# A change to a kernel

A Trainium2 kernel in raw Bass. Each change is traced through the code before it is run; then its result is given, and at the end why.

## The inputs

The reference program's inputs, by name, type and shape:

~~~text
L0_attn_x: float32 [4, 1024, 256]
L0_attn_in_proj_w: float32 [2176, 256]
L0_attn_conv_w: float32 [1024, 1, 4]
L0_attn_conv_b: float32 [1024]
L0_attn_A_param: float32 [16, 64, 64]
L0_attn_ln_w: float32 [1024]
L0_attn_ln_b: float32 [1024]
L0_attn_out_proj_w: float32 [256, 1024]
L0_ffn_router_weight: float32 [16, 256]
L0_ffn_e_bias: float32 [16]
L0_ffn_gate_w: float32 [16, 128, 256]
L0_ffn_up_w: float32 [16, 128, 256]
L0_ffn_down_w: float32 [16, 256, 128]
L0_ffn_sh_gate_w: float32 [256, 256]
L0_ffn_sh_up_w: float32 [256, 256]
L0_ffn_sh_down_w: float32 [256, 256]
~~~

## The kernel

This version passes the check below. Parts that the changes do not touch are left out, as marked.

~~~python
from contextlib import ExitStack
import concourse.bass as bass
from concourse import mybir
P = 128
D = 256
KT = D // P
TOK = 4096
TILE = 512
SUB = TILE // P
NT = TOK // TILE
E = 16
SH = 2
# ... lines 13 to 15 left out
NB = TOK // P
# ... lines 17 to 19 left out
GB = [SUB * n for n in GT]
GMAX = max(GB)
NP = NB // 2
PAIR0 = [2 * t for t in TILE0]
RP = [(4 * n + E) // 4 * 2 for n in GB]
XG_OF = (0, 1, 0)
# ... lines 26 to 31 stand in the diff
PER = 6
WORDS = [(2 * n + PER - 1) // PER for n in RP]
LOGITS = ((0, 0), (1, 0), (0, 2 * P))
ROUND = 8388608.0
# ... lines 36 to 41 left out
HALF = P // 2
# ... lines 43 to 55 left out
def pairs_of_tiles(eng, body):
    for par in range(2):
        body(par, par)
    with eng.Fori(1, NT // 2 - 1) as i:
        for par in range(2):
            body(i * 2 + par, par)
    for par in range(2):
        body(NT - 2 + par, par)
def more(t, ahead):
    return not isinstance(t, int) or t + ahead < NT
def combine_at(g, b):
    return (12 if g == 0 else 4) + 8 * b // 5
def ffn_events():
# ... lines 69 to 78 left out
    for g in range(NG):
        for i in range(RP[g]):
            yield "routed", (g, i)
    for r in (2, 3, 12, 13, 14, 15, 10, 11):
        yield "shared", r
UNITS_OF = {"route": 0, "both": SH, "shared": SH, "routed": 1}
EVENTS = list(ffn_events())
OUTPUTS = [(kind, n) for kind, n in EVENTS if kind != "route"]
def ffn_block(nc, ctx, whole, consts, label, src, dst, scratch, w, shared_sems, nth):
    ident, upper, ones_m = consts["ident"], consts["upper"], consts["ones"]
    def sb(name, shape, dt=F32):
        return ctx.enter_context(nc.sbuf_tensor(f"{label}_{name}", shape, dt))
# ... lines 91 to 103 left out
    wd = sb("wd", [P, NU, D])
    wr = sb("wr", [P, KT, E])
    xn = sb("xn", [P, NB, D])
    xin = sb("xin", [P, NT, SUB, D])
    xq = sb("xq", [P, XQ, SUB, D])
    gbuf = sb("gbuf", [P, GBUF, 4, D])
    yo = sb("yo", [P, YO, TILE])
    xT = sb("xT", [P, 2, TILE])
    sg = sb("sg", [P, 2, 2 * P])
    h = sb("h", [P, 2, 2 * P])
    hT = sb("hT", [P, 4, 2 * P])
    blank = gbuf[:, 0]
# ... lines 116 to 121 stand in the diff
    rstd = sb("rstd", [P, NT, SUB])
    nbias = sb("nbias", [P, NT, SUB])
    score_of = [sb("score0", [P, GMAX * E]), sb("score1", [P, GMAX * E])]
    sc_of = sb("sc", [P, GMAX * E])
# ... lines 126 to 151 left out
    small_in = sem("small_in")
# ... lines 153 to 155 left out
    x_in = sems("x_in", NT)
    q_in = sems("q_in", XQ)
    var_ready = sem("var_ready")
    rstd_ready = sem("rstd_ready")
    nbias_ready = sem("nbias_ready")
    xn_ready = sem("xn_ready")
    xT_in_psum = sem("xT_in_psum")
# ... lines 163 to 185 left out
    stored = sem("stored")
    chain = sem("chain")
    xg = [scratch["xg"][XG_OF[g]] for g in range(NG)]
# ... lines 189 to 193 left out
    at_event = {e: k for k, e in enumerate(EVENTS)}
# ... lines 195 to 198 left out
    EARLY = {(g + 1, i): t for g, i, t in EARLY if i < RP[g + 1]}
    AT_END = [t for t in (4, 1, 6, 5, 7) if t not in EARLY.values()]
    ROUTES = [(k, n) for k, (kind, n) in enumerate(EVENTS) if kind in ("route", "both")]
    COUNT_AT = [("both", 4), ("shared", 0), ("routed", (0, 5))]
    PACK_AT = [("both", 6), ("routed", (0, 1)), ("routed", (0, 9))]
# ... lines 204 to 206 left out
    def routed_before(g):
        return sum(RP[0:g])
    def quad_no(g, q):
        return routed_before(g) // 2 + q
# ... lines 211 to 222 left out
    def routed_units(j):
        return sum(kind == "routed" for kind, _, _, _ in UNITS[0:j])
# ... lines 225 to 231 left out
    def _(sp):
# ... lines 233 to 236 left out
        def fill(g):
            for q in range(RP[g] // 2):
                sp.dma_start(xg_v[g][q], blank).then_inc(filled[g], 16)
        def load_quad(g, q):
# ... lines 241 to 243 left out
            if load >= XQ:
                old = load - XQ
                og = max(i for i in range(NG) if quad_no(i, 0) <= old)
                sp.wait_ge(xT_in_psum, at_event["routed", (og, 2 * (old - quad_no(og, 0)) + 1)] + 1)
            sp.dma_start(xq[:, load % XQ], xg_v[g][q]).then_inc(q_in[load % XQ], 16)
        def store_y(g, i):
            n = routed_before(g) + i
# ... lines 251 to 253 left out
        def store_tile(t):
# ... lines 255 to 257 left out
            sp.dma_start(dst_v[t], xin[:, t]).then_inc(stored, 16)
        sp.dma_start(wr[:], w["router"]).then_inc(small_in, 16)
        sp.dma_start(bias[:], w["e_bias"].partition_broadcast(P)).then_inc(small_in, 16)
        for t in range(NT):
            sp.dma_start(xin[:, t], src_v[t]).then_inc(x_in[t], 16)
# ... lines 263 to 270 left out
        for q in range(XQ):
            load_quad(0, q)
        for g in range(2):
            for i in range(RP[g]):
                store_y(g, i)
                if i % 2 == 0:
                    if XQ + i // 2 < RP[g] // 2:
                        load_quad(g, XQ + i // 2)
                    else:
                        load_quad(g + 1, XQ + i // 2 - RP[g] // 2)
                if (g, i) in EARLY:
                    store_tile(EARLY[g, i])
        for i in range(RP[2]):
            store_y(2, i)
            if i % 2 == 0 and XQ + i // 2 < RP[2] // 2:
                load_quad(2, XQ + i // 2)
# ... lines 287 to 290 left out
        sp.wait_ge(stored, 16 * NT)
    @block.gpsimd
    def _(pool):
        G = nc.gpsimd
        pool.wait_ge(consts["ready"], consts["count"])
        G.memset(half_neg[:], -0.5).then_inc(init_done, 1)
# ... lines 297 to 301 left out
        for g in range(NG):
            G.memset(seg[g][:, :, 0:1], 0.0).then_inc(init_done, 1)
        pool.wait_ge(init_done, 1 + 2 * NG + fresh)
# ... lines 305 to 311 stand in the diff
                                     oob_is_err=False).then_inc(scattered[g], 16)
        def scatter_group(g):
            pool.wait_ge(rows_ready, g + 1)
# ... lines 315 to 321 stand in the diff
                    rstd_of(5 + b)
        def gather_group(g):
            upto = routed_before(g + 1)
            for s in range(YO):
                pool.wait_ge(yo_stored[s], 16 * len(range(s, upto, YO)))
            for b in range(GB[g]):
# ... lines 328 to 333 stand in the diff
                                         bounds_check=2 * RP[g] * P - 1,
                                         oob_is_err=False).then_inc(gathered[n % GBUF], 16)
        for t in range(6):
# ... lines 337 to 344 left out
    def _(act):
        A = nc.scalar
        def normalize(t):
            act.wait_ge(x_in[t], 16)
            act.wait_ge(nbias_ready, t + 1)
            for s in range(SUB):
                A.activation(xn[:, t * SUB + s, :], xin[:, t, s, :], ACT.Identity, bias=nbias[:, t, s:s + 1],
                             scale=rstd[:, t, s:s + 1]).then_inc(xn_ready, 1)
        def take_xT(k):
            act.wait_ge(xT_in_psum, k + 1)
# ... lines 355 to 362 left out
        def silu(j):
            act.wait_ge(gu_ready, j + 1)
            if UNITS[j][0] == "routed":
# ... lines 366 to 369 left out
        def take_y(g, i, yy):
            n = routed_before(g) + i
# ... lines 372 to 379 left out
        for k, (kind, n) in enumerate(EVENTS):
# ... lines 381 to 391 left out
            for u in range(UNITS_OF[kind]):
                silu(j)
                if done_at(j) and done_at(j)[0] == "routed":
# ... lines 395 to 397 left out
    def _(dve):
        V = nc.vector
# ... lines 400 to 407 left out
        def statistics(t):
            new_chain()
            dve.wait_ge(x_in[t], 16)
            for s in range(SUB):
                link(V.bn_stats(bn[:, s, :], xin[:, t, s, :]))
            for s in range(SUB):
                link(V.bn_aggr(mv[:, t, s, :], bn[:, s, :]))
            V.tensor_scalar(var[:, t], mv[:, t, :, 1], LN_EPS, None, ALU.add).then_inc(var_ready, 1)
        def shift_of(t):
            dve.wait_ge(rstd_ready, t + 1)
# ... lines 418 to 425 left out
        def route_group_sums(g):
# ... lines 427 to 430 left out
            link(V.tensor_tensor(by_block(sc_of, g, E), by_block(score_of[g % 2], g, E),
                                 bias[:].unsqueeze(1).broadcast_to([P, GB[g], E]), ALU.add))
# ... lines 433 to 438 left out
            link(V.tensor_tensor(gsum, top1, mid1, ALU.add))
        def route_group_ranks(g):
# ... lines 441 to 443 left out
            link(V.tensor_copy(grank, later[:].unsqueeze(1).broadcast_to([P, GB[g], GROUPS])))
            for d in range(1, GROUPS):
                m = GROUPS - d
                link(V.tensor_tensor(beats[:, :, 0:m], gsum[:, :, 0:m], gsum[:, :, d:], ALU.is_ge))
                link(V.tensor_tensor(grank[:, :, d:], grank[:, :, d:], beats[:, :, 0:m], ALU.add))
# ... lines 449 to 451 left out
            link(V.copy_predicated(seek[:, :, 0:E].rearrange("p s (g c) -> p s g c", c=EPG),
                                   gmask.unsqueeze(3).broadcast_to([P, GB[g], GROUPS, EPG]), by_group(sc_of, g)))
# ... lines 454 to 469 left out
        def place_bases(g):
# ... lines 471 to 475 left out
            link(V.tensor_tensor_scan(run.rearrange("p e s -> p (e s)"), seg[g][:].rearrange("p e s -> p (e s)"),
                                      tot.rearrange("p e s -> p (e s)"), 0.0, ALU.mult, ALU.add))
# ... lines 478 to 485 left out
        def place_rows(g):
            new_chain()
            run = run_of[:, 0:E * GB[g]].rearrange("p (e s) -> p s e", e=E)
            slot, s8, n = by_block(sc_of, g, E), by_block(s8_of, g, 8), 4 * GB[g]
# ... lines 490 to 512 left out
        def route_weights(g):
# ... lines 514 to 520 left out
            V.tensor_tensor(wt, wt, tsum.unsqueeze(2).broadcast_to([P, GB[g], E]), ALU.mult).then_inc(weights_ready, 1)
            dve.wait_ge(weights_ready, g + 1)
        def order_weights(g, ks):
            new_chain()
            same, slot, s8 = by_block(tot_of, g, E), by_block(sc_of, g, E), by_block(s8_of, g, 8)
# ... lines 526 to 540 left out
        def take_part(r, yy):
# ... lines 542 to 545 left out
            V.scalar_tensor_tensor(out=part, in0=y_ps[:, yy % 2], scalar=0.5, in1=part,
                                   op0=ALU.mult, op1=ALU.add).then_inc(part_out, 1)
        def combine(g, b):
# ... lines 549 to 553 left out
            dve.wait_ge(gathered[n % GBUF], 64 * (nth * NB // GBUF + n // GBUF + 1))
# ... lines 555 to 583 left out
        dve.wait_ge(small_in, 32)
# ... lines 585 to 654 left out
    def _(pe):
        T = nc.tensor
        def turn_x(k):
            kind, n = EVENTS[k]
            if kind == "routed":
                load = quad_no(n[0], n[1] // 2)
                pe.wait_ge(q_in[load % XQ], 16 * (load // XQ + 1))
                of = [xq[:, load % XQ, 2 * (n[1] % 2) + s, :] for s in range(2)]
            else:
                pe.wait_ge(xn_ready, SUB * (n // 2 + 1))
                of = [xn[:, 2 * n + s, :] for s in range(2)]
# ... lines 666 to 670 left out
            for s in range(2):
                for d in range(KT):
                    c = (2 * d + s) * P
                    last = T.transpose(xT_ps[:, k % 2, c:c + P], of[s][:, d * P:(d + 1) * P], ident[:])
            last.then_inc(xT_in_psum, 1)
# ... lines 676 to 690 left out
        def weight(of, e):
            if isinstance(e, int):
                return of[:, e, :]
            return of[:, bass.ds(e + SH, 1), :].rearrange("p o c -> p (o c)")
        def gate_up(j, k, experts):
            pe.wait_ge(xT_ready, k + 1)
            if j >= 2 and UNITS[j - 2][0] != "routed":
                pe.wait_ge(hT_done[j % 2], j // 2)
            if UNITS[j][0] == "routed":
# ... lines 700 to 717 left out
        def down(j, yy, experts):
            pe.wait_ge(hT_done[j % 2], j // 2 + 1)
            if UNITS[j][0] != "routed":
                pe.wait_ge(hT_done[(j - 1) % 2], (j - 1) // 2 + 1)
            if yy >= 2:
                if OUTPUTS[yy - 2][0] == "routed":
                    pe.wait_ge(y_out, outputs_before(("routed",), yy - 1))
# ... lines 725 to 727 left out
            units = [j] if kind == "routed" else [j - 1, j]
            for s in range(2):
                for i in units:
                    last = T.matmul(y_ps[:, yy % 2, s * D:(s + 1) * D], hT[:, i % 4, s * P:(s + 1) * P],
                                    weight(wd, experts[i][s]), start=(i == units[0]), stop=(i == units[-1]))
            last.then_inc(y_in_psum, 1)
        def count(g, k):
# ... lines 735 to 737 left out
            T.matmul(xT_ps[:, k % 2, n:2 * n], ones_m[:], m, start=True, stop=True).then_inc(counts_in_psum, 1)
# ... lines 739 to 745 left out
        pe.wait_ge(small_in, 32)
# ... lines 747 to 749 left out
        for k, (kind, n) in enumerate(EVENTS):
# ... lines 751 to 756 left out
            if kind == "routed" and n == (0, 0):
                for piece in range(1, len(PIECES_W)):
                    pe.wait_ge(w_in[piece], 32)
            for u in range(UNITS_OF[kind]):
                if j == 0:
                    pe.wait_ge(w_in[0], 32)
                if kind == "routed":
# ... lines 764 to 772 left out
                if kind == "routed" and (2 * n[1] + 2) % PER == 0 and n[1] + 1 < RP[n[0]]:
# ... lines 774 to 776 left out
                if j >= 1 and UNITS[j - 1][0] == "routed":
# ... lines 778 to 785 left out
def attn_block(nc, ctx, whole, consts, label, src, dst, scratch, w, used):
    ident = consts["ident"]
    def sb(name, shape, dt=F32):
        return ctx.enter_context(nc.sbuf_tensor(f"{label}_{name}", shape, dt))
# ... lines 790 to 794 left out
    xu_ps = psum("xu_ps", [P, 2, TILE])
# ... lines 796 to 800 left out
    wout = sb("wout", [P, CT, 2, D], F32R)
    taps = sb("taps", [P, CT, TAPS])
    vecs = sb("vecs", [P, 3, CT])
    bias_out = sb("bias_out", [P, D])
    rate = sb("rate", [P, 1])
    tab = sb("tab", [P, 4, P])
    chunk_decay = sb("chunk_decay", [P, 1])
    causal = sb("causal", [P, P], I32)
    flag_f = sb("flag_f", [P, 2])
# ... lines 810 to 816 stand in the diff
    rstd = sb("rstd", [P, SUB])
    xT_hi = sb("xT_hi", [P, 2, KT, TILE], F32R)
    xT_lo = sb("xT_lo", [P, 2, KT, TILE], F32R)
    bc = sb("bc", [P, 2, TILE])
# ... lines 821 to 845 left out
    yvar = sb("yvar", [P, 1])
    yrstd = sb("yrstd", [P, 1])
    yneg = sb("yneg", [P, 1])
# ... lines 849 to 862 stand in the diff
        yn_in_psum ynT_hi_ready ynT_lo_ready out_in_psum out_added u_in_psum S_ready S_hi_ready S_lo_ready
        res_in res_biased stored chain pchain flag_sum flag_ready bias_in_psum
        gx_out gbc_out gbc_in gx_in gh_ready pair_done gchain""".split()
    s = {n: sem(n) for n in names}
    def after(eng, name, count):
        if not isinstance(count, int) or count > 0:
            eng.wait_ge(s[name], count)
    def settle(eng):
        eng.wait_ge(s["init_p"], INIT_P)
# ... lines 872 to 878 left out
    wout_raw = stage[:, KT * NCOL:KT * NCOL + CT * D].rearrange("p (c d) -> p c d", c=CT)
# ... lines 880 to 882 left out
    block = ctx.enter_context(nc.Block())
    @block.sync
    def _(sp):
# ... lines 886 to 896 stand in the diff
        sp.dma_start(rate[0:HALF, :], w["A"][0, :].rearrange("(n o) -> n o", o=1)).then_inc(s["rate_in"], 16)
        sp.dma_start(rate[HALF:P, :], w["A"][0, :].rearrange("(n o) -> n o", o=1)).then_inc(s["rate_in"], 16)
        sp.dma_start(win_raw[1], w["in_proj"][:, :, PIECES[1][0]:PIECES[1][1]]).then_inc(s["w_in1"], 16)
        sp.dma_start(taps[:], w["conv_w"]).then_inc(s["small_in"], 16)
        for i, name in enumerate(("conv_b", "ln_w", "ln_b")):
            sp.dma_start(vecs[:, i, :], w[name]).then_inc(s["small_in"], 16)
        sp.dma_start(ga[:], w["A_pairs"]).then_inc(s["ga_in"], 16)
        sp.dma_start(S[:, 0:CT * NST].rearrange("p (j n) -> p j n", n=NST),
                     w["A"].rearrange("(j p) n -> p j n", p=P)).then_inc(s["a_in"], 16)
        sp.dma_start(sz[:, 0:NST], w["A"][0, :].partition_broadcast(P)).then_inc(s["a_in"], 16)
        sp.dma_start(wout_raw, w["out_proj"]).then_inc(s["w_out"], 16)
        for semaphore in used:
# ... lines 909 to 912 left out
        def tile_of(v, t):
            if isinstance(t, int):
                return v[:, t * SUB:(t + 1) * SUB, :]
            return v[:, bass.ds(sp.snap(t * SUB), SUB), :]
        def keep_bc(t, par):
            settle(sp)
            with sp.If(general == 1):
# ... lines 920 to 935 stand in the diff
            for q in range(SUB):
                if isinstance(t, int):
                    chunks, kept, sent = SUB * t + q + 1, 16 * (t + 1), 16 * (SUB * t + q + 1)
# ... lines 939 to 942 left out
                with sp.If(general == 1):
# ... lines 944 to 949 left out
                    with sp.Fori(0, PAIRS) as pair:
                        for c in range(2):
                            if c == 0:
                                sp.wait_ge(s["gx_out"], sent)
                            sp.dma_start(gx[c * HALF:(c + 1) * HALF, :],
                                         xg[bass.ds(pair * 2 + c, 1), :].broadcast_to([HALF, P])).then_inc(s["gx_in"], 16)
                        sp.wait_ge(s["pair_done"], 1)
# ... lines 957 to 968 stand in the diff
    def _(pool):
        links = [0]
        def link(ins):
# ... lines 972 to 977 left out
        G = nc.gpsimd
        made = [0]
        def make(ins):
            made[0] += 1
            ins.then_inc(s["init_p"], 1)
            pool.wait_ge(s["init_p"], made[0])
# ... lines 984 to 995 left out
        make(G.memset(half_neg[:], -0.5))
        make(G.memset(zeros[:], 0.0))
        make(G.memset(upper_twice[:], 0.0))
        make(G.affine_select(out=upper_twice[:].rearrange("p (i n) -> p i n", i=2),
                             in_=upper_twice[:].rearrange("p (i n) -> p i n", i=2), compare_op=ALU.not_equal, fill=1.0,
                             base=-HALF, pattern=[[0, 2], [-1, HALF]], channel_multiplier=1))
# ... lines 1002 to 1004 left out
        make(G.affine_select(out=causal[:], in_=causal[:], compare_op=ALU.is_ge, fill=0, base=0, pattern=[[1, P]],
                             channel_multiplier=-1))
        make(G.affine_select(out=pick[:, 0:1], in_=ones[:, 0:1], compare_op=ALU.is_ge, fill=0.0, base=HALF - 1,
                             pattern=[[0, 1]], channel_multiplier=-1))
        make(G.affine_select(out=pick[:, 1:2], in_=ones[:, 0:1], compare_op=ALU.is_ge, fill=0.0, base=-HALF,
                             pattern=[[0, 1]], channel_multiplier=1))
        def rstd_of(t):
            pool.wait_ge(s["var_ready"], t + 1)
            G.tensor_tensor(rstd[:], var[:], half_neg[:], ALU.pow).then_inc(s["rstd_ready"], 1)
        def scale_bc(t, par, parts=range(4)):
            pool.wait_ge(s["bc_copied"], 2 * (t + 1))
            for i in parts:
                k, n = ((0, P), (1, P), (0, HALF), (1, HALF))[i]
                to = g[0:n, i, :] if i < 3 else c_twice[0:HALF, par, :]
                G.tensor_tensor(to.rearrange("p (q t) -> p q t", q=SUB),
                                bc[0:n, k, :].rearrange("p (q t) -> p q t", q=SUB),
                                tab[0:n, i, :].unsqueeze(1).broadcast_to([n, SUB, P]), ALU.mult).then_inc(s["g_ready"], 1)
# ... lines 1022 to 1027 stand in the diff
            pool.wait_ge(s["raw_ready"], CT * t + j + 1)
            after(pool, "tap0_ready", CT * t + j)
            before = raw[:, j % 2, 0:TAPS - 1]
            end = raw[:, j % 2, TILE:TILE + TAPS - 1]
            if par == 0:
                link(G.tensor_tensor(carry[:, j, :], end, zeros[:], ALU.add))
                link(G.memset(before, 0.0))
            else:
                link(G.tensor_tensor(before, carry[:, j, :], zeros[:], ALU.add))
                link(G.tensor_copy(carry[:, j, :], end))
            if isinstance(t, int) and t == 0 and j % 2:
# ... lines 1039 to 1041 left out
            G.tensor_tensor(xs[:, par, j, :], xs[:, par, j, :], tap0[:], ALU.add).then_inc(s["tap0_ready"], 1)
        pool.wait_ge(s["init_a"], 1)
        G.tensor_scalar(rate[:], rate[:], -1.0, -MAX_RATE, ALU.mult, ALU.max).then_inc(s["rate_ready"], 1)
        rstd_of(0)
        a, b = SPLIT[0]
        pool.wait_ge(s["w_hi"], 2)
        G.tensor_tensor(win_lo[:, :, a:b], win_raw[1][:, :, 0:b - a], win_hi[:, :, a:b].bitcast(F32), ALU.subtract).then_inc(s["w_lo"], 1)
        rstd_of(1)
        pool.wait_ge(s["init_a"], 4)
        pool.wait_ge(s["small_in"], 64)
        pool.wait_ge(s["w_lo_v"], 2)
        for j in range(CT):
            first_tap(0, 0, j)
            if 1 <= j <= 4:
                scale_bc(0, 0, (j - 1,))
        rest_of_m(0, 0)
# ... lines 1058 to 1073 stand in the diff
                    pool.wait_ge(s["S_hi_ready"], c + 1)
                    G.tensor_tensor(S_split[0:HALF], S[0:HALF], S_split[0:HALF].bitcast(F32), ALU.subtract).then_inc(s["S_lo_ready"], 1)
                new_chain()
                settle(pool)
                pool.wait_ge(s["yvar_ready"], c + 1)
                link(G.tensor_tensor(yrstd[:], yvar[:], half_neg[:, 0:1], ALU.pow))
# ... lines 1080 to 1085 stand in the diff
                    first_tap(t + 1, nx, 2 * q + 2)
                if q == SUB - 1 and more(t, 2):
                    first_tap(t + 2, par, 0)
                if q == 1 and more(t, 2):
# ... lines 1090 to 1092 left out
    def _(act):
        A = nc.scalar
        act.wait_ge(s["rate_in"], 32)
        A.activation(rate[:], rate[:], ACT.Exp).then_inc(s["init_a"], 1)
        act.wait_ge(s["rate_ready"], 1)
        act.wait_ge(s["init_p"], INIT_P)
        A.activation(tab[:], expo, ACT.Exp, scale=rate[:, 0:1]).then_inc(s["init_a"], 1)
        act.wait_ge(s["init_a"], 2)
        A.mul(tab[0:HALF, 0, HALF:P], ones[0:HALF, 0:HALF], 0.0).then_inc(s["init_a"], 1)
        A.activation(chunk_decay[:], rate[:], ACT.Exp, scale=float(P)).then_inc(s["init_a"], 1)
        for n, (a, b) in enumerate(PIECES):
            act.wait_ge(s[f"w_in{n}"], 16)
            A.copy(win_hi[:, :, a:b], win_raw[n]).then_inc(s["w_hi"], 1)
        def round_xT(t, par):
            act.wait_ge(s["xT_in_psum"], t + 1)
            A.copy(xT_hi[:, par], mm_ps[:]).then_inc(s["xT_hi_ready"], 1)
        def copy_bc(t, par, i):
            act.wait_ge(s["bc_in_psum"], 2 * t + i + 1)
            after(act, "g_ready", 4 * t)
# ... lines 1112 to 1124 left out
        def copy_xp(t, par, j):
            act.wait_ge(s["xp_in_psum"], CT * t + j + 1)
            after(act, "conv_done", CT * t + j - 1)
# ... lines 1128 to 1133 left out
        def round_ynT(c):
            act.wait_ge(s["yn_in_psum"], c + 1)
            after(act, "out_in_psum", c)
            A.copy(ynT_hi[:].rearrange("p c t -> p (c t)"), zy_ps[:].rearrange("p b t -> p (b t)")).then_inc(s["ynT_hi_ready"], 1)
        def round_X(c):
            act.wait_ge(s["X_in_psum"], c + 1)
            after(act, "y_in_psum", c)
            A.copy(X_hi[:], xu_ps[:].rearrange("p b t -> p (b t)")).then_inc(s["X_hi_ready"], 1)
# ... lines 1142 to 1144 left out
        def silu_z(c):
            act.wait_ge(s["z_in_psum"], c + 1)
            after(act, "y_gated", c)
            A.activation(sz[:], zy_ps[:].rearrange("p b t -> p (b t)"), ACT.Silu).then_inc(s["z_ready"], 1)
        round_xT(0, 0)
        act.wait_ge(s["ga_in"], 16)
        A.activation(ga[:], ga[:], ACT.Exp).then_inc(s["init_a"], 1)
        act.wait_ge(s["init_a"], 5)
        A.activation(ga[:], ga[:], ACT.Exp, scale=-1.0).then_inc(s["init_a"], 1)
        act.wait_ge(s["a_in"], 32)
        A.activation(sz[:, NST:2 * NST], sz[:, 0:NST], ACT.Exp).then_inc(s["init_a"], 1)
        for i in range(2):
            copy_bc(0, 0, i)
        act.wait_ge(s["small_in"], 64)
        act.wait_ge(s["w_lo"], 1)
        act.wait_ge(s["w_lo_v"], 2)
        copy_xp(0, 0, 0)
        copy_xp(0, 0, 1)
        for j in range(2, CT):
            if j == 2:
                act.wait_ge(s["bias_in_psum"], 1)
                A.copy(bias_out[:], y_ps[:, 0, 0:D]).then_inc(s["init_a"], 1)
            silu_x(0, 0, j - 2)
            copy_xp(0, 0, j)
            if j == 3:
                act.wait_ge(s["init_v"], 2)
                A.copy(wout[:, :, 0, :], wout_raw).then_inc(s["w_hi"], 1)
# ... lines 1172 to 1180 left out
        act.wait_ge(s["w_lo_v"], 3)
# ... lines 1182 to 1184 left out
        def tile(t, par):
            nx = 1 - par
            for q in range(SUB):
                c = SUB * t + q
                if not (isinstance(c, int) and c == 0):
                    round_ynT(c - 1)
                if more(t, 1):
                    copy_xp(t + 1, nx, 2 * q + 1)
                if q == 3 and more(t, 2):
# ... lines 1194 to 1198 left out
                if more(t, 1):
                    silu_x(t + 1, nx, 2 * q)
                    if q == 0:
                        with act.If(general == 1):
                            settle(act)
                            act.wait_ge(s["gbc_out"], 16 * (t + 1))
                            copy_bc(t + 1, nx, 0)
                        with act.Else():
                            settle(act)
                            copy_bc(t + 1, nx, 0)
                        copy_bc(t + 1, nx, 1)
                    if q == 1:
                        round_g(t + 1, nx)
                    if q == 2:
                        round_bo(t + 1, nx)
                if q < SUB - 1:
                    normalize_y(c)
                    if more(t, 1):
                        copy_xp(t + 1, nx, 2 * q + 2)
                        round_X(c + 1)
                        silu_z(c + 1)
                        silu_x(t + 1, nx, 2 * q + 1)
                        if q == 2:
                            round_m(t + 1, nx)
# ... lines 1223 to 1225 left out
                else:
                    if more(t, 1):
                        silu_x(t + 1, nx, 2 * q + 1)
                    if more(t, 2):
                        copy_xp(t + 2, par, 0)
                    normalize_y(c)
                    if more(t, 1):
# ... lines 1233 to 1235 left out
        round_ynT(SUB * NT - 1)
    @block.vector
    def _(dve):
        V = nc.vector
# ... lines 1240 to 1247 left out
        def statistics(t):
            new_chain()
            dve.wait_ge(s["x_in"], 16 * (t + 1))
            for i in range(SUB):
                link(V.bn_stats(bn[:, i, :], x_ln[:, i, :]))
            for i in range(SUB):
                link(V.bn_aggr(mv[:, i, :], bn[:, i, :]))
            V.tensor_scalar(var[:], mv[:, :, 1], LN_EPS, None, ALU.add).then_inc(s["var_ready"], 1)
        def normalize(t):
            dve.wait_ge(s["rstd_ready"], t + 1)
            after(dve, "xT_in_psum", t)
# ... lines 1259 to 1266 stand in the diff
        def rest_of_g(t, par):
            dve.wait_ge(s["g_hi_ready"], 4 * (t + 1))
            for i in range(3):
                gh_, gl_, n = ((g1_hi[:, par, :], g1_lo[:, par, :], P), (g23_hi[:, 0, :], g23_lo[:, 0, :], P),
# ... lines 1271 to 1276 left out
        def mask_m(t, par):
            settle(dve)
            dve.wait_ge(s["m_in_psum"], t + 1)
            after(dve, "m_lo_ready", t)
            V.copy_predicated(m_full[:], causal[:].unsqueeze(1).broadcast_to([P, SUB, P]),
                              mm_ps[:, 1, :].rearrange("p (q t) -> p q t", q=SUB)).then_inc(s["m_masked"], 1)
        def convolve(t, par, j, since=1, to=TAPS - 1):
# ... lines 1284 to 1286 left out
            if isinstance(t, int) and t == 0 and j % 2:
                since = 0
            for k in range(since, to):
                ins = V.scalar_tensor_tensor(out=acc, in0=raw[:, j % 2, k:k + TILE], scalar=taps[:, j, k:k + 1], in1=acc,
                                             op0=ALU.mult, op1=ALU.add)
                if k < TAPS - 2:
                    link(ins)
                else:
                    ins.then_inc(s["conv_done"], 1)
        def rest_of_ynT(c):
# ... lines 1297 to 1306 stand in the diff
        dve.wait_ge(s["w_hi"], 1)
        V.tensor_tensor(win_lo[:, :, a:b], win_raw[0], win_hi[:, :, a:b].bitcast(F32), ALU.subtract).then_inc(s["w_lo_v"], 1)
        rest_of_xT(0, 0)
        a, b = SPLIT[1]
        dve.wait_ge(s["w_hi"], 2)
        V.tensor_tensor(win_lo[:, :, a:b], win_raw[1][:, :, a:b], win_hi[:, :, a:b].bitcast(F32), ALU.subtract).then_inc(s["w_lo_v"], 1)
        new_chain()
        dve.wait_ge(s["a_in"], 32)
        link(V.tensor_tensor(S[:, 0:CT * NST].rearrange("p (j n) -> p j n", n=NST),
                             S[:, 0:CT * NST].rearrange("p (j n) -> p j n", n=NST),
                             sz[:, 0:NST].unsqueeze(1).broadcast_to([P, CT, NST]), ALU.not_equal))
        link(V.tensor_reduce(flag_f[:, 0:1], S[:, 0:CT * NST], AX.X, ALU.max))
        dve.wait_ge(s["init_a"], 7)
        link(V.tensor_scalar(sz[:, NST:2 * NST], sz[:, NST:2 * NST], MAX_RATE, None, ALU.is_gt))
        link(V.tensor_reduce(flag_f[:, 1:2], sz[:, NST:2 * NST], AX.X, ALU.max))
        V.tensor_tensor(flag_f[:, 0:1], flag_f[:, 0:1], flag_f[:, 1:2], ALU.add).then_inc(s["init_v"], 1)
# ... lines 1323 to 1326 left out
        for j in range(CT):
            if j == 2:
                dve.wait_ge(s["bias_in_psum"], 1)
                V.tensor_tensor(wout_raw, wout_raw, vecs[:, 1, :].unsqueeze(2).broadcast_to([P, CT, D]),
                                ALU.mult).then_inc(s["init_v"], 1)
            if j == 5:
                dve.wait_ge(s["w_hi"], 3)
                V.tensor_tensor(wout[:, :, 1, :], wout_raw, wout[:, :, 0, :].bitcast(F32), ALU.subtract).then_inc(s["w_lo_v"], 1)
# ... lines 1335 to 1342 left out
        def rest_of_X(c):
            dve.wait_ge(s["X_hi_ready"], c + 1)
            V.tensor_tensor(X_lo[:], xu_ps[:].rearrange("p b t -> p (b t)"), X_hi[:].bitcast(F32),
                            ALU.subtract).then_inc(s["X_lo_ready"], 1)
        rest_of_X(0)
        def statistics_y(c):
# ... lines 1349 to 1354 left out
            V.tensor_scalar(yvar[:], ymv[:, 1:2], LN_EPS, None, ALU.add).then_inc(s["yvar_ready"], 1)
        def tile(t, par):
            nx = 1 - par
            for q in range(SUB):
                c = SUB * t + q
                start = isinstance(c, int) and c == 0
# ... lines 1361 to 1363 left out
                with dve.If(general == 1):
# ... lines 1365 to 1372 left out
                    with dve.Fori(0, PAIRS) as pair:
# ... lines 1374 to 1378 left out
                        V.tensor_tensor_scan(gh, ga[:, bass.ds(pair, 1)].broadcast_to([P, P]), gx,
                                             gs[:, bass.ds(pair, 1)], ALU.mult, ALU.add).then_inc(s["gchain"], 1)
# ... lines 1381 to 1387 left out
                with dve.Else():
                    dve.wait_ge(s["u_in_psum"], c + 1)
                    after(dve, "S_lo_ready", c)
                    u = xu_ps[:].rearrange("p b t -> p (b t)")
                    if first:
                        V.tensor_copy(S[:], u).then_inc(s["S_ready"], 1)
                    else:
                        V.scalar_tensor_tensor(out=S[:], in0=S[:], scalar=chunk_decay[:, 0:1], in1=u,
                                               op0=ALU.mult, op1=ALU.add).then_inc(s["S_ready"], 1)
                if more(t, 1):
                    convolve(t + 1, nx, 2 * q)
                dve.wait_ge(s["y_in_psum"], c + 1)
                dve.wait_ge(s["z_ready"], c + 1)
                after(dve, "yn_in_psum", c)
                V.tensor_tensor(yn[:], y_ps[:].rearrange("p b t -> p (b t)"), sz[:], ALU.mult).then_inc(s["y_gated"], 1)
                if q < SUB - 1:
                    if q == 2 and more(t, 1):
                        rest_of_bo(t + 1, nx)
                    statistics_y(c)
# ... lines 1407 to 1419 stand in the diff
                        rest_of_g(t + 1, nx)
                    if q == 2 and more(t, 2):
                        normalize(t + 2)
                    rest_of_X(c + 1)
                else:
# ... lines 1425 to 1437 stand in the diff
            nc.tensor.matmul(out, w_hi, x_hi, start=start, stop=False)
            nc.tensor.matmul(out, w_hi, x_lo, start=False, stop=False)
            return nc.tensor.matmul(out, w_lo, x_hi, start=False, stop=stop)
        def transpose_xn(t):
            pe.wait_ge(s["xn_ready"], SUB * (t + 1))
            after(pe, "raw_ready", CT * t)
            for k in range(KT):
                for i in range(SUB):
                    last = nc.tensor.transpose(mm_ps[:, k, i * P:(i + 1) * P], xn[:, i, k * P:(k + 1) * P], ident[:])
            last.then_inc(s["xT_in_psum"], 1)
# ... lines 1448 to 1452 left out
        def project_bc(t, par):
            for i, col in enumerate((COL_BC, COL_CB)):
                if isinstance(t, int) and t == 0:
# ... lines 1456 to 1462 left out
        def decays(t, par):
            pe.wait_ge(s["raw_ready"], CT * t + (CT if isinstance(t, int) and t == 0 else 6))
# ... lines 1465 to 1478 left out
        def transpose_yn(c):
            pe.wait_ge(s["z_ready"], min(c + 2, SUB * NT) if isinstance(c, int) else c + 2)
# ... lines 1481 to 1484 left out
        def project_out(c):
            pe.wait_ge(s["ynT_lo_ready"], c + 1)
            pe.wait_ge(s["S_ready"], min(c + 2, SUB * NT) if isinstance(c, int) else c + 2)
            for j in range(CT):
                for i in range(2):
                    nc.tensor.matmul(xu_ps[:, 0, 0:D], ynT_hi[:, j, :], wout[:, j, i, :], start=(j == 0 and i == 0), stop=False)
                last = nc.tensor.matmul(xu_ps[:, 0, 0:D], ynT_lo[:, j, :], wout[:, j, 0, :], start=False,
                                        stop=(j == CT - 1))
            last.then_inc(s["out_in_psum"], 1)
        def project_z(c, par, q, n):
            if n == 0:
                after(pe, "ynT_lo_ready", c - 1)
# ... lines 1497 to 1503 left out
        def transpose_x(t, c, par, q):
            if q == 0:
                pe.wait_ge(s["xs_ready"], CT * (t + 1))
            if isinstance(c, int) and c < 2:
                after(pe, "S_ready", c)
            for j in tuple(range(SUB, CT)) + tuple(range(SUB)):
                if j == 0 and not (isinstance(c, int) and c < 2):
                    pe.wait_ge(s["out_added"], c - 1)
                last = nc.tensor.transpose(xu_ps[:, j // SUB, (j % SUB) * P:(j % SUB + 1) * P],
# ... lines 1513 to 1516 left out
        pe.wait_ge(s["w_lo_v"], 1)
        project_bc(0, 0)
        pe.wait_ge(s["w_lo_v"], 2)
        pe.wait_ge(s["w_lo"], 1)
        project_x(0, 0, 0, "bc_copied", 1)
        project_x(0, 0, 1, "bc_copied", 2)
        pe.wait_ge(s["init_v"], 1)
        pe.wait_ge(s["init_p"], INIT_P)
        nc.tensor.matmul(zy_ps[:, 0, 0:1], consts["ones"][:], flag_f[:, 0:1], start=True, stop=True).then_inc(s["flag_sum"], 1)
        pe.wait_ge(s["w_out"], 16)
        pe.wait_ge(s["small_in"], 64)
        for j in range(CT):
            last = nc.tensor.matmul(y_ps[:, 0, 0:D], vecs[:, 2, j:j + 1].broadcast_to([P, P]), wout_raw[:, j, :],
# ... lines 1530 to 1543 left out
        pe.wait_ge(s["init_a"], 8)
        pe.wait_ge(s["w_lo_v"], 3)
        general = pe.value_load(flag[0:1, 0:1], min_val=0, max_val=1)
        def tile(t, par):
            nx = 1 - par
            for q in range(SUB):
                c = SUB * t + q
                start = isinstance(c, int) and c == 0
# ... lines 1552 to 1555 left out
                with pe.If(general == 1):
                    nc.tensor.matmul(xu_ps[:, 0, 0:2], ident[:], pick[:], start=True, stop=True).then_inc(s["u_in_psum"], 1)
                with pe.Else():
                    if q == 0:
                        pe.wait_ge(s["bo_lo_ready"], t + 1)
                    for n in range(2):
                        cols = slice(n * TILE, (n + 1) * TILE)
                        last = product(xu_ps[:, n, :], bo_hi[:, par, q, :], bo_lo[:, par, q, :], X_hi[:, cols], X_lo[:, cols],
                                       True, True)
                    last.then_inc(s["u_in_psum"], 1)
                after(pe, "y_gated", c)
# ... lines 1567 to 1707 left out
~~~

## The check

Each version is built for the chip and then run in the instruction-level simulator with its race detector on. The run must end, and the outputs must be finite and agree with the reference within bounds. A version can fail by a data race, a semaphore race, a deadlock, NaN or inf, wrong values, a read of memory that it has not written, or a refusal by the build. The simulator fills memory that was never written with NaN and refuses most reads of bytes that still belong to an earlier tile.

## Change 1, to the kernel above

~~~diff
--- before.py
+++ after.py
@@ -26,6 +26,8 @@
 XQ = 4
 YO = 4
 GBUF = 4
+REST_SCATTER = (0, 2, 1)
+REST_GATHER = (0, 0, 0)
 PIECES_W = [(0, SH), (SH, SH + 6), (SH + 6, SH + 11), (SH + 11, NU)]
 NORMALIZE_AT = {("both", 4): 3, ("both", 6): 4, ("both", 7): 5, ("shared", 8): 6, ("shared", 9): 7}
 LATE = (2, 3, 10, 11)
@@ -116,6 +118,7 @@
     bias = sb("bias", [P, E])
     later = sb("later", [P, GROUPS])
     half_neg = sb("half_neg", [P, SUB])
+    idle = sb("idle", [P, 2 * NB])
     bn = sb("bn", [P, SUB, 6])
     mv = sb("mv", [P, NT, SUB, 2])
     var = sb("var", [P, NT, SUB])
@@ -305,7 +308,13 @@
         def rstd_of(t):
             pool.wait_ge(var_ready, t + 1)
             G.tensor_tensor(rstd[:, t], var[:, t], half_neg[:], ALU.pow).then_inc(rstd_ready, 1)
+        rests = [0]
+        def rest():
+            G.tensor_tensor(idle[:, rests[0]:rests[0] + 1], ones_m[:, 0:1], half_neg[:, 0:1], ALU.pow)
+            rests[0] += 1
         def scatter(g, b):
+            if REST_SCATTER[g] and b and b % REST_SCATTER[g] == 0:
+                rest()
             for k in range(4):
                 G.indirect_dma_start(xg[g], bass.IndirectOffsetOnAxis(ap=rows[g][:, b, k:k + 1], axis=0),
                                      xn[:, SUB * TILE0[g] + b, :], None, bounds_check=2 * RP[g] * P - 1,
@@ -315,7 +324,8 @@
             if fresh and g < 2:
                 pool.wait_ge(filled[g], 16 * (RP[g] // 2))
             if XG_OF[g] != g:
-                pool.wait_ge(xT_in_psum, at_event["routed", (XG_OF[g], RP[XG_OF[g]] - 1)] + 1)
+                for slot in range(XQ):
+                    pool.wait_ge(q_in[slot], 16 * len(range(slot, routed_before(XG_OF[g] + 1) // 2, XQ)))
             for b in range(GB[g]):
                 scatter(g, b)
                 if g == 0 and b in (1, 2):
@@ -328,6 +338,8 @@
                 n = SUB * TILE0[g] + b
                 if n >= GBUF:
                     pool.wait_ge(combined, n - GBUF + 1)
+                if REST_GATHER[g] and b and b % REST_GATHER[g] == 0:
+                    rest()
                 for k in range(4):
                     G.indirect_dma_start(gbuf[:, n % GBUF, k, :], None, yg[g],
                                          bass.IndirectOffsetOnAxis(ap=rows[g][:, b, k:k + 1], axis=0),
@@ -810,7 +822,7 @@
     flag = sb("flag", [P, 1], I32)
     half_neg = sb("half_neg", [P, SUB])
     x_ln = sb("x_ln", [P, SUB, D])
-    xn = sb("xn", [P, SUB, D])
+    xn = x_ln
     bn = sb("bn", [P, SUB, 6])
     mv = sb("mv", [P, SUB, 2])
     var = sb("var", [P, SUB])
@@ -849,14 +861,14 @@
     ynb = sb("ynb", [P, 1])
     ynT_hi = sb("ynT_hi", [P, CT, P], F32R)
     ynT_lo = sb("ynT_lo", [P, CT, P], F32R)
-    x_res = sb("x_res", [P, SUB, D])
+    x_res = sb("x_res", [P, 2, SUB, D])
     ga = sb("ga", [P, PAIRS])
     gx, gb, gc, gh = (S[:, i * P:(i + 1) * P] for i in range(4))
     gbc = S[:, 4 * P:6 * P].rearrange("p (k t) -> p k t", k=2)
     gs = S_split[:, 0:PAIRS].bitcast(F32)
     pick = sb("pick", [P, 2])
     upper_twice = sb("upper_twice", [P, P])
-    names = """rate_ready w_in0 w_in1 small_in rate_in a_in ga_in w_out w_hi w_lo w_lo_v init_p init_v init_a x_in ln_read var_ready rstd_ready
+    names = """rate_ready w_in0 w_in1 small_in rate_in a_in ga_in w_out w_hi w_lo w_lo_v init_p init_v init_a x_in var_ready rstd_ready
         xn_ready xT_in_psum xT_hi_ready xT_lo_ready bc_in_psum bc_copied g_ready g_hi_ready g_lo_ready bo_in_psum
         bo_hi_ready bo_lo_ready m_in_psum m_masked m_hi_ready m_lo_ready xp_in_psum raw_ready tap0_ready conv_done
         xs_ready X_in_psum X_hi_ready X_lo_ready z_in_psum z_ready y_in_psum y_gated yvar_ready ynb_ready yn_ready
@@ -886,11 +898,11 @@
         def load_x(t):
             if isinstance(t, int):
                 if t:
-                    sp.wait_ge(s["ln_read"], t)
+                    sp.wait_ge(s["xT_in_psum"], t)
                 sp.dma_start(x_ln[:], src_v[:, t * SUB:(t + 1) * SUB, :]).then_inc(s["x_in"], 16)
             else:
                 at = sp.snap(t * SUB)
-                sp.wait_ge(s["ln_read"], t)
+                sp.wait_ge(s["xT_in_psum"], t)
                 sp.dma_start(x_ln[:], src_v[:, bass.ds(at, SUB), :]).then_inc(s["x_in"], 16)
         load_x(0)
         sp.dma_start(win_raw[0], w["in_proj"][:, :, PIECES[0][0]:PIECES[0][1]]).then_inc(s["w_in0"], 16)
@@ -920,16 +932,17 @@
                 sp.wait_ge(s["bc_copied"], 2 * (t + 1))
                 sp.dma_start(bcg[par], bc[:]).then_inc(s["gbc_out"], 16)
         keep_bc(0, 0)
-        def store(t):
+        def store(t, par):
             settle(sp)
             to = tile_of(dst_v, t)
             sp.wait_ge(s["out_added"], SUB * (t + 1))
-            sp.dma_start(to, x_res[:]).then_inc(s["stored"], 16)
-        def load_res(t):
+            sp.dma_start(to, x_res[:, par]).then_inc(s["stored"], 16)
+        def load_res(t, par):
             settle(sp)
             of = tile_of(src_v, t)
-            after(sp, "stored", 16 * t)
-            sp.dma_start(x_res[:], of).then_inc(s["res_in"], 16)
+            after(sp, "stored", 16 * (t - 1))
+            sp.dma_start(x_res[:, par], of).then_inc(s["res_in"], 16)
+        load_res(0, 0)
         def tile(t, par):
             if more(t, 2):
                 load_x(t + 2)
@@ -957,12 +970,13 @@
                         sp.sem_clear(s["pair_done"])
                 if q == 0:
                     if not (isinstance(t, int) and t == 0):
-                        store(t - 1)
-                    load_res(t)
+                        store(t - 1, 1 - par)
+                    if more(t, 1):
+                        load_res(t + 1, 1 - par)
                 if q == 1 and more(t, 1):
                     keep_bc(t + 1, 1 - par)
         pairs_of_tiles(sp, tile)
-        store(NT - 1)
+        store(NT - 1, 1)
         sp.wait_ge(s["stored"], 16 * NT)
         sp.wait_ge(s["x_in"], 16 * NT)
     @block.gpsimd
@@ -1022,6 +1036,10 @@
         def rest_of_m(t, par):
             pool.wait_ge(s["m_hi_ready"], t + 1)
             G.tensor_tensor(m_lo[:, par], m_full[:], m_hi[:, par].bitcast(F32), ALU.subtract).then_inc(s["m_lo_ready"], 1)
+        def add_bias(t, par):
+            pool.wait_ge(s["res_in"], 16 * (t + 1))
+            G.tensor_tensor(x_res[:, par], x_res[:, par], bias_out[:].unsqueeze(1).broadcast_to([P, SUB, D]),
+                            ALU.add).then_inc(s["res_biased"], 1)
         def first_tap(t, par, j):
             new_chain()
             settle(pool)
@@ -1058,16 +1076,13 @@
         pool.wait_ge(s["w_lo_v"], 3)
         pool.wait_ge(s["init_a"], 8)
         first_tap(1, 1, 0)
+        add_bias(0, 0)
         pool.wait_ge(s["flag_ready"], 1)
         general = pool.value_load(flag[0:1, 0:1], min_val=0, max_val=1)
         def tile(t, par):
             nx = 1 - par
             for q in range(SUB):
                 c = SUB * t + q
-                if q == 1:
-                    pool.wait_ge(s["res_in"], 16 * (t + 1))
-                    G.tensor_tensor(x_res[:], x_res[:], bias_out[:].unsqueeze(1).broadcast_to([P, SUB, D]),
-                                    ALU.add).then_inc(s["res_biased"], 1)
                 if more(t, 1):
                     first_tap(t + 1, nx, 2 * q + 1)
                 with pool.If(general == 0):
@@ -1080,6 +1095,8 @@
                 G.tensor_tensor(ynb[:], yneg[:], yrstd[:], ALU.mult).then_inc(s["ynb_ready"], 1)
                 if q == 0 and more(t, 1):
                     scale_bc(t + 1, nx)
+                if q == 2 and more(t, 1):
+                    add_bias(t + 1, nx)
                 if q == 3 and more(t, 1):
                     rest_of_m(t + 1, nx)
                 if q < SUB - 1 and more(t, 1):
@@ -1259,8 +1276,6 @@
             for i in range(SUB):
                 V.tensor_scalar(xn[:, i, :], x_ln[:, i, :], mv[:, i, 0:1], rstd[:, i:i + 1],
                                 ALU.subtract, ALU.mult).then_inc(s["xn_ready"], 1)
-            dve.wait_ge(s["xn_ready"], SUB * (t + 1))
-            V.memset(bn[:, 0, 0:1], 0.0).then_inc(s["ln_read"], 1)
         def rest_of_xT(t, par):
             dve.wait_ge(s["xT_hi_ready"], t + 1)
             V.tensor_tensor(xT_lo[:, par], mm_ps[:], xT_hi[:, par].bitcast(F32), ALU.subtract).then_inc(s["xT_lo_ready"], 1)
@@ -1297,10 +1312,10 @@
             dve.wait_ge(s["ynT_hi_ready"], c + 1)
             V.tensor_tensor(ynT_lo[:].rearrange("p c t -> p (c t)"), zy_ps[:].rearrange("p b t -> p (b t)"),
                             ynT_hi[:].rearrange("p c t -> p (c t)").bitcast(F32), ALU.subtract).then_inc(s["ynT_lo_ready"], 1)
-        def add_out(t, c, q):
+        def add_out(t, par, c, q):
             dve.wait_ge(s["out_in_psum"], c + 1)
             dve.wait_ge(s["res_biased"], t + 1)
-            V.tensor_tensor(x_res[:, q, :], xu_ps[:, 0, 0:D], x_res[:, q, :], ALU.add).then_inc(s["out_added"], 1)
+            V.tensor_tensor(x_res[:, par, q, :], xu_ps[:, 0, 0:D], x_res[:, par, q, :], ALU.add).then_inc(s["out_added"], 1)
         statistics(0)
         normalize(0)
         a, b = PIECES[0]
@@ -1407,13 +1422,13 @@
                     if q == 2 and more(t, 1):
                         mask_m(t + 1, nx)
                     if q == 1:
-                        add_out(t, c - 1, q - 1)
+                        add_out(t, par, c - 1, q - 1)
                     if more(t, 1):
                         convolve(t + 1, nx, 2 * q + 1)
                     if q == 0 and not start:
-                        add_out(t - 1, c - 1, SUB - 1)
+                        add_out(t - 1, nx, c - 1, SUB - 1)
                     if q == 2:
-                        add_out(t, c - 1, q - 1)
+                        add_out(t, par, c - 1, q - 1)
                     if q == 0 and more(t, 2):
                         statistics(t + 2)
                     if q == 1 and more(t, 1):
@@ -1425,13 +1440,13 @@
                     if more(t, 2):
                         rest_of_xT(t + 2, par)
                     statistics_y(c)
-                    add_out(t, c - 1, q - 1)
+                    add_out(t, par, c - 1, q - 1)
                     if more(t, 1):
                         convolve(t + 1, nx, 2 * q + 1)
                         rest_of_X(c + 1)
         pairs_of_tiles(dve, tile)
         rest_of_ynT(SUB * NT - 1)
-        add_out(NT - 1, SUB * NT - 1, SUB - 1)
+        add_out(NT - 1, 1, SUB * NT - 1, SUB - 1)
     @block.tensor
     def _(pe):
         def product(out, w_hi, w_lo, x_hi, x_lo, start, stop):
~~~

### Trace

1. The hunks in order.
- Constants `REST_SCATTER = (0, 2, 1)` and `REST_GATHER = (0, 0, 0)`.
- New SBUF tensor `idle`, `[P, 2 * NB]` = [128, 64].
- `rest()`: a GpSimd `pow` into one column of `idle`, called from `scatter`.
- `scatter_group`: the wait on `xT_in_psum` becomes four waits on `q_in[slot]`.
- `gather_group`: `rest()` behind `REST_GATHER`, all zero.
- Attention: `xn = x_ln`; `x_res` becomes `[P, 2, SUB, D]`; `ln_read` leaves the names.
- `load_x` waits on `xT_in_psum` in place of `ln_read`.
- `store` and `load_res` take `par`; `load_res` waits `16 * (t - 1)`; `load_res(0, 0)` is issued early; at `q == 0` come `store(t - 1, 1 - par)` and `load_res(t + 1, 1 - par)`.
- `add_bias(t, par)` replaces the inline add, called before the loop and at `q == 2` for `t + 1`.
- `normalize` loses its wait on `xn_ready` and the `memset` on `bn`.
- `add_out` takes `par`.

2. `rest()`. It reads `ones_m[:, 0:1]` and `half_neg[:, 0:1]`, both SBUF, both from partition 0, so GpSimd may touch them. `pool.wait_ge(consts["ready"], ...)` covers `ones_m`, and `pool.wait_ge(init_done, 1 + 2 * NG + fresh)` covers the memset of `half_neg`. Each call writes a fresh column. Group 0 makes no call, group 1 at most half its blocks, group 2 fewer than its blocks, and all blocks number NB = 32, so the index stays under 64. Nothing reads `idle`. The neighbours are indirect DMAs that touch `xn`, `rows` and `xg`, not `idle`. `REST_GATHER[g]` is 0, so that branch emits nothing.

3. The `q_in` waits. `XG_OF = (0, 1, 0)`, so only g = 2 takes the branch and overwrites `xg[0]`. Its readers are the quad loads of group 0, numbered 0 to `RP[0] // 2 - 1`, which equals `routed_before(1) // 2` loads. Slot s receives loads s, s+4, and so on, 16 each, which is the count waited for. Can a later load fill that count? Load n+4 is issued only after `xT_in_psum` shows quad n transposed, and `turn_x` waited for `q_in` of load n in full. One DMA per slot is in flight, so the count is clean. Group 0's scatters precede those loads through lines left out at 241 to 243.

4. `xn = x_ln`. `normalize(t)` now writes `x_ln[:, i, :]` in place, same slice in and out, with no partial overlap. The earlier reader `bn_stats` is linked into `var_ready`, then `rstd_ready`, which `normalize` waits for. `load_x(t)` overwrites `x_ln` after `xT_in_psum >= t`: the transposes of tile t-1 are complete, and they waited `xn_ready >= SUB * t`. The increment rides on the last transpose, and matmuls complete in program order according to the Trainium skill (TensorE: Matmul & The Clock Gate). `statistics(t)` waits `x_in >= 16 * (t + 1)`, with one load in flight at a time.

5. Does the new wait close a cycle? SP enters `tile(0)` with `load_x(2)`, needing `xT_in_psum >= 2`, the transposes of tile 1. Pool runs `first_tap(1, 1, 0)` before its loop, which waits `raw_ready >= CT + 1`, a projection of tile 1, so tile 1 is transposed in the prologue. `load_x(3)` in `tile(1)` needs tile 2 transposed. DVE does `normalize(2)` at `q == 2` and `rest_of_xT(2, par)` at `q == 3` of `tile(0)`; with `general == 0` that needs from SP `load_x(2)` and `load_res` issued earlier. The PE call site is left out. No cycle shows in the printed lines.

6. The removed block in `normalize`. Gone are `dve.wait_ge(xn_ready, SUB * (t + 1))` and the `ln_read` increment. The next `statistics(t + 1)` waits on `x_in`, whose load follows the transposes and therefore `xn_ready`, so `mv` and `bn` are rewritten after `normalize(t)` read them. Pool's `rstd_of(t + 1)` waits `var_ready >= t + 2`, later still. That ordering survives.

7. Space. `x_res` grows by 4 × 256 × 4 = 4096 bytes a partition and `xn` frees 4096. `idle` adds 256 bytes in the other block.

8. Slots of `x_res`. Tile t uses slot t % 2. `load_res(0, 0)` fills slot 0 before the loop; `after(sp, "stored", -16)` emits nothing. `tile(0)`, `q == 0`: no store, `load_res(1, 1)` with count 0, no wait, slot 1 unused so far. `add_bias(0, 0)` waits `res_in >= 16` and follows `init_a >= 8` for `bias_out`. `add_out` uses `par` for tile t and `nx` for tile t-1; the last call uses slot 1 for tile 7, as does `store(NT - 1, 1)`. The indices agree.

9. The wait in `load_res` on later trips. `tile(1)`, `q == 0`: `store(0, 0)` waits `out_added >= 4` and reads slot 0, taking `stored` from 0 to 16. Next is `load_res(2, 0)`, which writes slot 0 and waits `stored >= 16 * (2 - 1)` = 16. That is store 0 complete. `tile(2)`: `store(1, 1)` takes it to 32, `load_res(3, 1)` waits 32. `tile(6)`: `store(5, 1)` gives 96, `load_res(7, 1)` waits 96. Each store is waited out before the next is issued. `tile(7)` issues `store(6, 0)` with no load, then `store(7, 1)`; two are in flight on `stored`, but the only wait is the full 128.

10. `res_in`. Two loads now share it early: `load_res(0, 0)` in the prologue and `load_res(1, 1)` at `q == 0` of `tile(0)`. Pool's `add_bias(0, 0)` waits `res_in >= 16`. Is the second load issued only after the first has landed or that wait has passed? Between them SP runs `load_x(2)`, waiting on `xT_in_psum >= 2`, and the `If(general == 1)` body. The transposes of tile 1 precede `first_tap(1, 1, 0)`, which precedes `add_bias(0, 0)`, so that wait does not reach `res_in`. `settle(sp)` waits on `init_p`, and `load_res(1, 1)` has count 0 on `stored`. With `general == 0` no printed line between the two loads depends on anything Pool does after `add_bias(0, 0)`. The `flag_ready` that SP needs for `general` is awaited by Pool after `add_bias`, not produced by it. The Trainium skill (DMA: Bandwidth & Descriptors) states that with two DMAs in flight on one semaphore, the later one's increments can fill the count before the earlier has landed. So `res_in >= 16` can be met by either load, and the increments run 0 to 32 with no wait at 16 ordered between them.

11. Later loads. `load_res(2, 0)` follows `store(0, 0)`, which needs `out_added >= 4`. The fourth add comes at `q == 0` of DVE's `tile(1)`, after `statistics_y(4)`; `add_bias(1, 1)` sits at `q == 2` of Pool's `tile(0)`, before Pool's `S_lo_ready` for c = 3, which DVE awaits at c = 4. The wait for 32 has passed by then, and the pattern repeats to tile 7. `res_biased` reaches t + 2 only after store t-1, in Pool's order, one increment each.

12. Weighing. The FFN changes, the in-place `x_ln` and the slot indices close on printed lines, and no cycle appears. The one open place is step 10: the first two residual loads increment `res_in` with nothing between them, while Pool waits for 16. Lines 872 to 878 and 957 to 968 outside the diff are partly left out, and the printed ones give no such order. The missing order holds on every schedule and lies at the start of the attention block. The forecast is a semaphore race on `res_in`, with a data race on `x_res[:, 0]` as the same fault under another name.

Verdict before the run: it fails with a semaphore race (chance of passing: 17 in 100).

### Result

The version failed with a semaphore race.

~~~text
SemaphoreRace: Pool (I-11275) waits for semaphore $217 at_res_in >= 16, which can be met by SP (I-10117) (incremented it to 16) and also by SP (I-10155) (incremented it to 32): on hardware the wait may pass after either.
~~~

## Trying a fix

Step 10 found this fault. The message's 16 is Pool's wait in `add_bias(0, 0)` on `res_in`; I-10117 is likely `load_res(0, 0)`, and I-10155, reaching 32, `load_res(1, 1)`. Each load must wait until all earlier loads have landed.

~~~diff
--- before.py
+++ after.py
@@ -942,4 +942,5 @@
             of = tile_of(src_v, t)
             after(sp, "stored", 16 * (t - 1))
+            after(sp, "res_in", 16 * t)
             sp.dma_start(x_res[:, par], of).then_inc(s["res_in"], 16)
         load_res(0, 0)
~~~

`load_res(t)` now starts after `16 * t`, so its increment is ordered after those that Pool's wait for the previous tile counted. For tile 0 nothing is emitted, and for tile 1 the wait is 16. It depends only on loads already issued, so it closes no cycle and adds no space. The remaining risk is a fault in the shared `x_ln` or the scatter changes that the first message hid; the printed orders there hold. Chance of passing: 84 in 100.

The patched version passed the check.

The pass confirms that the order between the first two residual loads was what the check missed; the patched version was not run on a chip. It cures the fault and gives up the overlap of those two loads; on later trips the order already held. "Each load must wait" is too strong: issue after Pool's wait, or one semaphore per slot of `x_res`, would also do.

## Why change 1 failed

By the Trainium skill (DMA: Bandwidth & Descriptors), a later DMA's increments can fill the count before an earlier one lands. In the passing kernel `load_res(t)` waited `stored >= 16 * t`; that store needed `out_added`, hence `res_biased >= t`, hence the earlier `res_in` wait.

A chip is exposed too: the add can read partitions of slot 0 that have not landed, and the late write then erases the bias (not run).

The trace in hindsight. Step 10 decided it, with the right semaphore, loads and values. Step 6 says "`mv` and `bn` are rewritten after `normalize(t)` read them": the changed `normalize` reads `x_ln`, `mv` and `rstd`, not `bn`. Step 12 says "957 to 968 outside the diff are partly left out": those lines stand in the diff; besides 872 to 878, the omitted ones between the two loads lie earlier in SP's `tile` (939 to 942 and 944 to 949). Steps 3, 4, 5 and the `flag_ready` remark in step 10 rested on left-out lines. Step 11 argued through `S_lo_ready`, which covers only `general == 0`. The message shows that no omitted line orders the two loads; the patched version's pass bears out the conclusions of steps 2 to 9, not each sentence in them, and for the simulator only.

To carry over. When a loaded buffer gains a second slot and its reuse wait moves back one trip, evaluate that wait on the first trips, where it can vanish, and check that each DMA on the shared semaphore that a wait does not count is issued only after the counted ones have landed or that wait has passed.
